# Reordered steady-state schedule on four engines, with the second layernorm's bias step moved between engines and the skip and attention matmuls separated

A Trainium2 kernel in raw Bass, reviewed for correctness before it was run.

## The reference

~~~python
import numpy as np
import jax
import jax.numpy as jnp
def _softmax(x, axis=-1):
    return jax.nn.softmax(x, axis=axis)
def _gelu(x):
    return jax.nn.gelu(x, approximate=True)
def _silu(x):
    return jax.nn.silu(x)
def _sigmoid(x):
    return jax.nn.sigmoid(x)
def _layernorm(x, axis=-1, eps=1e-05):
    m = jnp.mean(x, axis=axis, keepdims=True)
    v = jnp.var(x, axis=axis, keepdims=True)
    return (x - m) / jnp.sqrt(v + eps)
def _scatter_add(tgt, idx, src, axis=0):
    return tgt.at[idx].add(src)
def _segment_sum(src, seg, n):
    return jax.ops.segment_sum(src, seg, n)
kernel_name = 'mk_xattn_ffn_d1_seqx_r4_925c16'
def setup_inputs(seed: int=0):
    np.random.seed(seed)
    _w = jnp.asarray
    def _rec_inputs():
        import jax
        import jax.numpy as jnp
        _rk = jax.random.key(seed)
        x = -0.0003929 + 0.9999 * jax.random.normal(jax.random.fold_in(_rk, 1), (32, 128, 1024), jnp.float32)
        _lenS = 128 - jax.random.randint(jax.random.fold_in(_rk, 7), (32,), 0, max(1, 128 // 4) + 1, jnp.int32)
        _lenS2 = 128 - jax.random.randint(jax.random.fold_in(_rk, 8), (32,), 0, max(1, 128 // 4) + 1, jnp.int32)
        _ctx_1024P = jax.random.normal(jax.random.fold_in(_rk, 11), (32, 16, 256), jnp.float32)
        _ctx_1024c = jax.random.dirichlet(jax.random.fold_in(_rk, 511), 0.3 * jnp.ones((16,), jnp.float32), (32, 128))
        _ctx_1024t = jnp.einsum('bsk,bkd->bsd', _ctx_1024c, _ctx_1024P)
        _ctx_1024t = _ctx_1024t * jax.lax.rsqrt(jnp.mean(jnp.square(_ctx_1024t)) + 1e-12) * 0.953939
        ctx_1024 = -1.39393e-06 + 0.999914 * (_ctx_1024t + 0.3 * jax.random.normal(jax.random.fold_in(_rk, 611), (32, 128, 256), jnp.float32))
        return (x, ctx_1024)
    x, ctx_1024 = _rec_inputs()
    def _L0_xattn_setup():
        import jax, jax.numpy as jnp
        import numpy as np
        import math
        DIM_V = 128
        key = jax.random.key(seed)
        k1, k2, k3, k4, k5, k6 = jax.random.split(key, 6)
        B, C, N, M = (8, DIM_V, 1024, 256)
        pcd_up = jax.random.normal(k1, (B, C, N), dtype=jnp.float32)
        pcd_down = jax.random.normal(k2, (B, C, M), dtype=jnp.float32)
        s = 1.0 / math.sqrt(C)
        Wq = jax.random.normal(k3, (C, C), dtype=jnp.float32) * s
        Wk = jax.random.normal(k4, (C, C), dtype=jnp.float32) * s
        Wv = jax.random.normal(k5, (C, C), dtype=jnp.float32) * s
        Wskip = jax.random.normal(k6, (C, C), dtype=jnp.float32) * s
        return {'pcd_up': pcd_up, 'pcd_down': pcd_down, 'Wq': Wq, 'Wk': Wk, 'Wv': Wv, 'Wskip': Wskip}
    _L0_xattn_all = _L0_xattn_setup()
    _L0_xattn_in = {k: v for k, v in _L0_xattn_all.items() if k in ('Wq', 'Wk', 'Wv', 'Wskip')}
    del _L0_xattn_all
    def _L0_ffn_setup():
        import jax, jax.numpy as jnp
        import numpy as np
        B, S, IN, OUT = (4, 512, 1024, 1024)
        def _dequant_weight(qweight, scales, zeros):
            low = qweight & 15
            high = qweight >> 4 & 15
            w_int = jnp.stack([low, high], axis=1).reshape(-1, qweight.shape[1])
            zp = jnp.round(zeros / scales)
            return (w_int.astype(jnp.float32) - zp.T) * scales.T
        key = jax.random.key(seed)
        k_x, k_q, k_s, k_z, k_b = jax.random.split(key, 5)
        x = jax.random.normal(k_x, (B, S, IN), dtype=jnp.float32)
        qweight = jax.random.randint(k_q, (IN // 2, OUT), 0, 64, dtype=jnp.int32)
        scales = jax.random.uniform(k_s, (OUT, 1), minval=0.01, maxval=0.05, dtype=jnp.float32)
        zeros = jax.random.normal(k_z, (OUT, 1), dtype=jnp.float32) * 0.1
        bias = jax.random.normal(k_b, (OUT,), dtype=jnp.float32) * 0.02
        return {'x': x, 'qweight': qweight, 'scales': scales, 'zeros': zeros, 'bias': bias}
    _L0_ffn_all = _L0_ffn_setup()
    _L0_ffn_in = {k: v for k, v in _L0_ffn_all.items() if k in ('qweight', 'scales', 'zeros', 'bias')}
    del _L0_ffn_all
    return {'x': x, 'ctx_1024': ctx_1024, 'L0_xattn_Wq': _L0_xattn_in['Wq'], 'L0_xattn_Wk': _L0_xattn_in['Wk'], 'L0_xattn_Wv': _L0_xattn_in['Wv'], 'L0_xattn_Wskip': _L0_xattn_in['Wskip'], 'L0_ffn_qweight': _L0_ffn_in['qweight'], 'L0_ffn_scales': _L0_ffn_in['scales'], 'L0_ffn_zeros': _L0_ffn_in['zeros'], 'L0_ffn_bias': _L0_ffn_in['bias']}
def reference(x, ctx_1024, L0_xattn_Wq, L0_xattn_Wk, L0_xattn_Wv, L0_xattn_Wskip, L0_ffn_qweight, L0_ffn_scales, L0_ffn_zeros, L0_ffn_bias):
    import jax
    import jax.numpy as jnp
    def _L0_xattn_ref(pcd_up, pcd_down, Wq, Wk, Wv, Wskip):
        import jax, jax.numpy as jnp
        import numpy as np
        import math
        DIM_V = 128
        q = jnp.einsum('oc,bcn->bon', Wq, pcd_up)
        k = jnp.einsum('oc,bcm->bom', Wk, pcd_down)
        v = jnp.einsum('oc,bcm->bom', Wv, pcd_down)
        C = q.shape[1]
        scale = jnp.sqrt(jnp.asarray(C, dtype=q.dtype))
        energy = jnp.einsum('bcn,bcm->bnm', q, k) / scale
        attention = jax.nn.softmax(energy, axis=-1)
        x = jnp.einsum('bnm,bcm->bcn', attention, v)
        skip = jnp.einsum('oc,bcn->bon', Wskip, pcd_up)
        return skip + x
    def _L0_ffn_ref(x, qweight, scales, zeros, bias):
        import jax, jax.numpy as jnp
        import numpy as np
        B, S, IN, OUT = (4, 512, 1024, 1024)
        def _dequant_weight(qweight, scales, zeros):
            low = qweight & 15
            high = qweight >> 4 & 15
            w_int = jnp.stack([low, high], axis=1).reshape(-1, qweight.shape[1])
            zp = jnp.round(zeros / scales)
            return (w_int.astype(jnp.float32) - zp.T) * scales.T
        w = _dequant_weight(qweight, scales, zeros)
        y = jnp.einsum('bsi,io->bso', x.astype(jnp.float32), w) + bias
        return y.astype(x.dtype)
    x = x + _L0_xattn_ref(_layernorm(x, axis=-1), ctx_1024, L0_xattn_Wq, L0_xattn_Wk, L0_xattn_Wv, L0_xattn_Wskip)
    x = x + _L0_ffn_ref(_layernorm(x, axis=-1), L0_ffn_qweight, L0_ffn_scales, L0_ffn_zeros, L0_ffn_bias)
    return x
_drawn_inputs = setup_inputs
def setup_inputs(seed=0):
    import zlib
    import numpy as np
    out = dict(_drawn_inputs(seed))
    spreads = {}
    factors = {'L0_ffn_zeros': 8.0, 'L0_ffn_bias': 8.0}
    for name, (base, spread) in spreads.items():
        noise = np.random.default_rng([zlib.crc32(name.encode()), seed]).standard_normal(out[name].shape)
        drawn = base * np.exp(spread * noise) if base else spread * noise
        out[name] = jnp.asarray(drawn.astype(out[name].dtype))
    for name, factor in factors.items():
        out[name] = (out[name] * factor).astype(out[name].dtype)
    return out
~~~

## The kernel before

This version passed the check below.

Parts that the change does not touch are left out, as marked.

~~~python
import numpy as np
import concourse.bass as bass
from concourse import mybir
from contextlib import ExitStack
F32 = mybir.dt.float32
F32R = mybir.dt.float32r
F16 = mybir.dt.float16
BF16 = mybir.dt.bfloat16
I32 = mybir.dt.int32
ALU = mybir.AluOpType
ACT = mybir.ActivationFunctionType
AX = mybir.AxisListType
def xattn_ffn_program(nc, x, ctx_in, wq, wk, wv, wskip, qweight, scales, zeros, bias, out):
    B, C, N = x.shape
    M = ctx_in.shape[2]
    OUT = qweight.shape[1]
    P = nc.NUM_PARTITIONS
    HALF = 512
    HALVES = N // HALF
    NT = N // P
    MT = M // P
    CHUNKS = 4
    TPC = NT // CHUNKS
    KT = N // P
    QT = qweight.shape[0] // P
    ZT = OUT // P
    EPS = 1e-5
    XN_SCALE = 1024.0
    P_SCALE = 2.0 ** 14
    V_TOP = 2.0 ** 15
    TINY = 1e-10
    SM_SCALE = 1.0 / float(np.sqrt(np.float32(C)))
    ZERO, SCALE, RECIP, QUOT, SPLIT, PRODS, REM, TMP, WORK, TERMS = 0, 1, 2, 3, 4, 8, 12, 13, 14, 16
    PARTS, ROWS = 3, 16
    ROUND = float(2 ** 23)
    es = ExitStack()
    with es:
        def sb(name, shape, dt=F32):
            return es.enter_context(nc.sbuf_tensor("sb_" + name, shape, dt))
        def pb(name, shape, dt=F32):
            return es.enter_context(nc.psum_tensor("ps_" + name, shape, dt))
        def sem(name):
            return es.enter_context(nc.semaphore("s_" + name))
# ... lines 44 to 46 left out
        KEY, VAL, SKIP = range(3)
# ... lines 48 to 84 left out
        st1, st2 = (sb(n, [P, HALVES, 6]) for n in ("st1", "st2"))
        mv1, mv2 = (sb(n, [P, 2]) for n in ("mv1", "mv2"))
        rstd1 = sb("rstd1", [P, 2])
        ve1, ve2, rstd2, nb2, rs2 = (sb(n, [P, 1]) for n in ("ve1", "ve2", "rstd2", "nb2", "rs2"))
        ps_e = [pb(f"e{k}", [P, TPC, M]) for k in range(2)]
        ps_o = [pb(f"o{k}", [P, HALF]) for k in range(HALVES)]
# ... lines 91 to 104 left out
        xc_done, xchi_done, xclo_done = (sem(n) for n in ("xc", "xchi", "xclo"))
        amax_done, kv_done, t_step, kvhi_done, kvlo_done = (sem(n) for n in ("amax", "kv", "t_step", "kvhi", "kvlo"))
        scores_done, max_done, exp_done = sems("scores", CHUNKS), sems("max", CHUNKS), sems("exp", CHUNKS)
        rsum_done, norm_done = sems("rsum", CHUNKS), sems("norm", CHUNKS)
        phi_done, plo_done, pt_loaded = sems("phi", HALVES), sems("plo", HALVES), sems("pt_loaded", HALVES)
        attn_done, x1_done = sems("attn", HALVES), sems("x1", HALVES)
        st2_done, mv2_done, ve2_done, rstd2_done = (sem(n) for n in ("st2", "mv2", "ve2", "rstd2"))
        nb2_done, xn_done, xnhi_done, xnlo_done = (sem(n) for n in ("nb2", "xn", "xnhi", "xnlo"))
        last_lo_done, last_hi_loaded = sem("last_lo"), sem("last_hi_loaded")
        rs_step, rs_done = sem("rs_step"), sem("rs")
# ... lines 115 to 202 left out
        def _(pool):
# ... lines 204 to 216 left out
            def write_out(c, h):
# ... lines 218 to 221 left out
                pool.tensor_tensor(o_sb[:, c % 2, cols], prod[:, h, :], x1[:, c % 3, cols],
                                   ALU.add).then_inc(out_done[h], 1)
            def normalise(b, j):
                pool.wait_ge(rsum_done[j], b + 1)
                for t in range(TPC):
                    last = pool.tensor_scalar(prob[:, j, t, :], prob[:, j, t, :], rsum[:, j, t:t + 1], P_SCALE,
                                              ALU.mult, ALU.mult)
                last.then_inc(norm_done[j], 1)
            def inverse_std1(m):
                pool.wait_ge(ve1_done, m + 1)
                if ran(m, 2):
                    pool.wait_ge(kvlo_done, m - 1)
                pool.tensor_tensor(rstd1[:, m % 2:m % 2 + 1], ve1[:, :], neg_half[:, :],
                                   ALU.pow).then_inc(rstd1_done, 1)
            def centred_lo(n, h):
                if h == 0:
                    pool.wait_ge(xchi_done, n)
                cols = slice(h * HALF, (h + 1) * HALF)
                pool.tensor_tensor(xc_lo[:, n % 3, cols], xc[:, cols], xc_hi[:, n % 3, cols].bitcast(F32),
                                   ALU.subtract).then_inc(xclo_done, 1)
            def inverse_std2(a):
                pool.wait_ge(ve2_done, a + 1)
                if ran(a, 1):
                    pool.wait_ge(xn_done, a)
                pool.tensor_tensor(rstd2[:, :], ve2[:, :], neg_half[:, :], ALU.pow).then_inc(rstd2_done, 1)
                pool.wait_ge(rstd2_done, a + 1)
                pool.tensor_scalar(nb2[:, :], mv2[:, 0:1], rstd2[:, :], -1.0, ALU.mult,
                                   ALU.mult).then_inc(nb2_done, 1)
            def split_row_sum(a):
                part = xn_lo[:, KT, :].bitcast(BF16)
                pool.wait_ge(xn_done, a + 1)
                if a == 0:
                    pool.wait_ge(seed_made, 4)
                else:
                    pool.wait_ge(xnt_loaded[(a - 1) % 2], nth(a - 1, 2, 32))
                pool.tensor_copy(part[:, 0:3], rs2[:, 0:1].broadcast_to((P, 3))).then_inc(rs_step, 1)
                pool.wait_ge(rs_step, 3 * a + 1)
                pool.tensor_tensor(rs_rest[:, :], rs2[:, :], part[:, 0:1], ALU.subtract).then_inc(rs_step, 1)
                pool.wait_ge(rs_step, 3 * a + 2)
                pool.tensor_copy(part[:, 3:5], rs_rest[:, 0:1].broadcast_to((P, 2))).then_inc(rs_step, 1)
                pool.wait_ge(rs_step, 3 * a + 3)
                pool.tensor_tensor(part[:, 5:6], rs_rest[:, :], part[:, 3:4], ALU.subtract).then_inc(rs_done, 1)
            def xn_low(a):
                pool.wait_ge(xnhi_done, a + 1)
                for k in (0, KT // 2) if a < B - 1 else (0,):
                    last = pool.tensor_tensor(xn_lo[:, k:k + KT // 2, :], xn[:, k:k + KT // 2, :],
                                              xn_hi[:, k:k + KT // 2, :], ALU.subtract)
                last.then_inc(xnlo_done, 1)
            zp_count = [0]
            def link(ins):
                zp_count[0] += 1
                ins.then_inc(zp_step, 1)
                pool.wait_ge(zp_step, zp_count[0])
            def zp(k, n=1):
                return zp_sb[:, k:k + n, :]
            def split(hi, lo, v, tmp):
                link(pool.tensor_scalar(tmp, v, 4097.0, None, ALU.mult))
                link(pool.tensor_tensor(hi, tmp, v, ALU.subtract))
                link(pool.tensor_tensor(hi, tmp, hi, ALU.subtract))
                link(pool.tensor_tensor(lo, v, hi, ALU.subtract))
            def zero_point_quotient():
                pool.wait_ge(zs_loaded, 48)
                split(zp(SPLIT + 2), zp(SPLIT + 3), zp(SCALE), zp(TMP))
                pool.wait_ge(recip_done, 1)
                link(pool.tensor_tensor(zp(QUOT), zp(ZERO), zp(RECIP), ALU.mult))
                split(zp(SPLIT), zp(SPLIT + 1), zp(QUOT), zp(TMP))
            def zero_point_remainder():
                link(pool.tensor_tensor(zp(PRODS, 4).rearrange("p (u v) t -> p u v t", v=2),
                                        zp(SPLIT, 2).unsqueeze(2).broadcast_to((P, 2, 2, ZT)),
                                        zp(SPLIT + 2, 2).unsqueeze(1).broadcast_to((P, 2, 2, ZT)), ALU.mult))
                for k in range(4):
                    link(pool.tensor_tensor(zp(REM), zp(REM if k else ZERO), zp(PRODS + k), ALU.subtract))
                link(pool.tensor_tensor(zp(TMP), zp(REM), zp(RECIP), ALU.mult))
                link(pool.tensor_tensor(zp(QUOT), zp(QUOT), zp(TMP), ALU.add))
            def zero_point_rounding():
                size, sign, small = zp(WORK), zp(WORK + 1), zp(TMP)
                link(pool.tensor_scalar(sign, zp(QUOT), 0.0, 2.0, ALU.is_ge, ALU.mult))
                link(pool.tensor_scalar(sign, sign, 1.0, None, ALU.subtract))
                link(pool.tensor_tensor(size, zp(QUOT), sign, ALU.mult))
                link(pool.tensor_scalar(small, size, ROUND, None, ALU.is_lt))
                link(pool.tensor_scalar(size, size, ROUND, None, ALU.add))
                link(pool.tensor_scalar(size, size, ROUND, None, ALU.subtract))
                link(pool.tensor_tensor(size, size, sign, ALU.mult))
                link(pool.tensor_tensor(size, size, zp(QUOT), ALU.subtract))
                link(pool.tensor_tensor(size, size, small, ALU.mult))
                link(pool.tensor_tensor(zp(QUOT), zp(QUOT), size, ALU.add))
            def seed_sources():
                link(pool.tensor_scalar(zp(TERMS), zp(QUOT), -1.0 / XN_SCALE, None, ALU.mult))
                link(pool.tensor_tensor(zp(TERMS + 1), bias_sb[:, :].unsqueeze(1), zp(RECIP), ALU.mult))
                part = [term_parts[:, k, :, :] for k in range(PARTS)]
                link(pool.tensor_copy(part[0], zp(TERMS, 2)))
# ... lines 313 to 318 left out
            def run_in():
                inverse_std1(0)
                zero_point_quotient()
                inverse_std1(1)
                normalise(0, 0)
                normalise(0, 1)
                centred_lo(1, 0)
                normalise(0, 2)
                centred_lo(1, 1)
                normalise(0, 3)
                zero_point_remainder()
                inverse_std1(2)
                normalise(1, 0)
                centred_lo(2, 0)
                normalise(1, 1)
                centred_lo(2, 1)
                zero_point_rounding()
                inverse_std1(3)
                normalise(1, 2)
                normalise(1, 3)
                inverse_std2(0)
                seed_sources()
                split_row_sum(0)
                xn_low(0)
            def step(t):
                m, n, b, a, q, c = t + 2, t + 1, t, t - 1, t - 2, t - 3
                if 0 <= c < B - 1:
                    write_out(c, 1)
                if ran(b):
                    normalise(b, 0)
                if ran(m):
                    inverse_std1(m)
                if ran(n):
                    centred_lo(n, 0)
                if ran(b):
                    normalise(b, 1)
                    normalise(b, 2)
                if ran(n):
                    centred_lo(n, 1)
                if ran(a):
                    inverse_std2(a)
                if ran(b):
                    normalise(b, 3)
                if ran(q) and a < B - 1:
                    write_out(q, 0)
                if ran(a):
                    split_row_sum(a)
                    xn_low(a)
                if ran(q) and a >= B - 1:
                    write_out(q, 0)
            run_in()
            run_steps(step, 2)
        @block.scalar
        def _(act):
            for dst, src in ((wk_sb, wk), (wq_sb, wq)):
                act.dma_start(dst[:, :], src).then_inc(wkq_loaded, 16)
            for dst, src in ((zp_sb[:, ZERO, :], zeros), (zp_sb[:, SCALE, :], scales), (bias_sb[:, :], bias)):
                act.dma_start(dst, src.rearrange("a (p t) -> (a p) t", t=ZT)).then_inc(zs_loaded, 16)
            def keep_projections():
                act.wait_ge(proj_done, 2)
                for k in (VAL, SKIP):
                    act.activation(proj[:, k, :], ps_m[:, (k - VAL) * C:(k - VAL + 1) * C], ACT.Copy,
                                   scale=(1.0, -1.0)[k - VAL]).then_inc(proj_kept, 1)
            def centre(n):
                act.wait_ge(mv1_done, n + 1)
                if ran(n, 1):
                    act.wait_ge(xclo_done, HALVES * n)
                act.activation(xc[:, :], x_sb[:, n % 4, :], ACT.Identity, bias=mv1[:, 0:1],
# ... lines 387 to 412 left out
            def values_hi(n):
# ... lines 414 to 418 left out
                act.activation(v_hi[:, n % 3, :], ps_kv[:, M:2 * M], ACT.Copy,
                               scale=v_scale[:, :]).then_inc(kvhi_done, 1)
            def exps(b, j):
                act.wait_ge(max_done[j], b + 1)
# ... lines 423 to 427 left out
                done.then_inc(exp_done[j], 1)
            def probs_hi(b, h):
                act.wait_ge(norm_done[2 * h], b + 1)
                act.wait_ge(norm_done[2 * h + 1], b + 1)
# ... lines 432 to 436 left out
            def apply_norm2(a):
                act.wait_ge(nb2_done, a + 1)
                if ran(a, 1):
                    act.wait_ge(xnlo_done, a)
                    act.wait_ge(rs_done, a)
                act.activation(xn[:, :, :].rearrange("c (t e) r -> c t e r", e=2),
                               x1[:, a % 3, :].rearrange("c (t r e) -> c t e r", e=2, r=P),
                               ACT.Identity, bias=nb2[:, :], scale=rstd2[:, :],
                               accum_out=rs2[:, :]).then_inc(xn_done, 1)
            def xn_high(a):
                act.wait_ge(xn_done, a + 1)
                if ran(a, 1):
                    act.wait_ge(xnt_loaded[(a - 1) % 2], nth(a - 1, 2, 32))
# ... lines 450 to 455 left out
            def run_in():
# ... lines 457 to 466 left out
                exps(0, 2)
                probs_hi(0, 0)
                exps(0, 3)
                values_hi(0)
                exps(1, 0)
                probs_hi(0, 1)
                centre(2)
                exps(1, 1)
                centred_hi(2)
                values_hi(1)
                unpack(0)
                exps(1, 2)
                probs_hi(1, 0)
                exps(1, 3)
                unpack(1)
                keys_hi(2)
                values_hi(2)
                probs_hi(1, 1)
                apply_norm2(0)
                xn_high(0)
            def step(t):
                n, b, a = t + 1, t, t - 1
                if ran(n):
                    centre(n)
                if ran(b):
                    exps(b, 0)
                if ran(n):
                    keys_hi(n)
                    values_hi(n)
                    centred_hi(n)
                if ran(b):
                    exps(b, 1)
                if t == 2:
                    unpack(2)
                if ran(b):
                    exps(b, 2)
                    probs_hi(b, 0)
                if t == 2:
                    unpack(3)
                if ran(b):
                    exps(b, 3)
                if ran(a):
                    apply_norm2(a)
                if ran(b):
                    probs_hi(b, 1)
                if ran(a):
                    xn_high(a)
            run_in()
            run_steps(step, 2)
        @block.vector
        def _(dve):
            def scale_weights():
                dve.wait_ge(wvs_loaded, 32)
                dve.tensor_reduce(wsum[:, :], wv_sb[:, :], AX.X, ALU.add,
                                  apply_absolute_value=True).then_inc(w_step, 1)
                dve.wait_ge(w_step, 1)
                dve.tensor_scalar(wmax[:, :], wsum[:, :], TINY, None, ALU.max).then_inc(w_step, 1)
                dve.wait_ge(w_step, 2)
                dve.reciprocal(rw[:, :], wmax[:, :]).then_inc(w_step, 1)
                dve.tensor_scalar(w_inv[:, :], wmax[:, :], 1.0 / P_SCALE, None, ALU.mult).then_inc(w_step, 1)
                dve.wait_ge(w_step, 4)
                for w in (wv_sb, wskip_sb):
                    dve.tensor_scalar(w[:, :], w[:, :], rw[:, :], None, ALU.mult).then_inc(w_scaled, 1)
            def stats1(m, h):
                if h == 0:
# ... lines 532 to 535 left out
            def aggregate1(m):
# ... lines 537 to 539 left out
                dve.bn_aggr(mv1[:, :], st1[:, :, :]).then_inc(mv1_done, 1)
            def variance1(m):
                dve.wait_ge(mv1_done, m + 1)
                if ran(m, 1):
                    dve.wait_ge(rstd1_done, m)
                dve.tensor_scalar(ve1[:, :], mv1[:, 1:2], EPS, 1.0, ALU.add, ALU.mult).then_inc(ve1_done, 1)
            def context_max(m):
                dve.wait_ge(ctx_loaded[m % 2], nth(m, 2))
                if ran(m, 2):
                    dve.wait_ge(kv_done, m - 1)
                dve.tensor_reduce(amax[:, m % 2:m % 2 + 1], ctx_sb[:, m % 2, :], AX.X, ALU.max,
                                  apply_absolute_value=True).then_inc(amax_done, 1)
            def value_scale(n):
                dve.wait_ge(kv_done, n + 1)
                dve.tensor_scalar(t_scale[:, :], ps_m[:, HALF - 1:HALF], TINY, 1.0 / V_TOP, ALU.max,
                                  ALU.mult).then_inc(t_step, 1)
                dve.wait_ge(t_step, 4 * n + 1)
                dve.reciprocal(v_scale[:, :], t_scale[:, :]).then_inc(t_step, 1)
                dve.tensor_scalar(o_scale[:, n % 3:n % 3 + 1], t_scale[:, :], w_inv[:, :], None,
                                  ALU.mult).then_inc(t_step, 1)
                dve.wait_ge(t_step, 4 * n + 3)
                dve.wait_ge(rstd1_done, n + 1)
                dve.tensor_scalar(sk_scale[:, :], v_scale[:, :], rstd1[:, n % 2:n % 2 + 1], P_SCALE, ALU.mult,
                                  ALU.mult).then_inc(t_step, 1)
            def keep_key():
                dve.wait_ge(key_done, 1)
                dve.tensor_scalar(proj[:, KEY, :], ps_o[0][:, 0:C], -SM_SCALE, None, ALU.mult).then_inc(key_kept, 1)
            def first_centred_lo(h):
                cols = slice(h * HALF, (h + 1) * HALF)
                dve.wait_ge(xchi0_done, h + 1)
                dve.tensor_tensor(xc_lo[:, 0, cols], xc[:, cols], xc_hi[:, 0, cols].bitcast(F32),
                                  ALU.subtract).then_inc(xclo_done, 1)
            def keys_lo(n):
                src = (ps_o[1], ps_y[0], ps_kv)[min(n, 2)]
                if n == 2:
                    dve.wait_ge(kvhi_done, 3)
                dve.wait_ge(khi_done, n + 1)
                dve.scalar_tensor_tensor(k_lo[:, n % 2, :], src[:, 0:M], rstd1[:, n % 2:n % 2 + 1],
                                         k_hi[:, n % 2, :].bitcast(F32), ALU.mult, ALU.subtract).then_inc(klo_done, 1)
            def values_lo(n):
                dve.wait_ge(kvhi_done, n + 1)
                dve.scalar_tensor_tensor(wsk_lo[:, n % 3, :], proj[:, SKIP, :], sk_scale[:, :],
                                         wsk_hi[:, n % 3, :].bitcast(F32), ALU.mult, ALU.subtract)
                dve.scalar_tensor_tensor(v_lo[:, n % 3, :], ps_kv[:, M:2 * M], v_scale[:, :],
                                         v_hi[:, n % 3, :], ALU.mult, ALU.subtract).then_inc(kvlo_done, 1)
            def row_max(b, j):
                dve.wait_ge(scores_done[j], b + 1)
                dve.tensor_reduce(neg_max[:, j, :], ps_e[j % 2][:, :, :], AX.X, ALU.max,
                                  negate=True).then_inc(max_done[j], 1)
            def invert(b, j):
                dve.wait_ge(exp_done[j], b + 1)
                dve.reciprocal(rsum[:, j, :], esum[:, j, :]).then_inc(rsum_done[j], 1)
            def probs_lo(b, h):
                dve.wait_ge(phi_done[h], b + 1)
                dve.tensor_tensor(p_lo[:, h, :, :].rearrange("n k (t m) -> n k t m", m=P),
                                  prob[:, 2 * h:2 * h + 2, :, :].rearrange("n j t (k m) -> n k (j t) m", m=P),
                                  p_hi[:, h, :, :].rearrange("n k (t m) -> n k t m", m=P),
                                  ALU.subtract).then_inc(plo_done[h], 1)
            def residual(a, h):
                cols = slice(h * HALF, (h + 1) * HALF)
                dve.wait_ge(attn_done[h], a + 1)
                if ran(a, 3) and h == 0:
                    dve.wait_ge(out_done[1], a - 2)
                dve.scalar_tensor_tensor(x1[:, a % 3, cols], ps_o[h][:, :], o_scale[:, a % 3:a % 3 + 1],
                                         x_sb[:, a % 4, cols], ALU.mult, ALU.add).then_inc(x1_done[h], 1)
            def stats2(a, h):
                dve.wait_ge(x1_done[h], a + 1)
                last = dve.bn_stats(st2[:, h, :], x1[:, a % 3, h * HALF:(h + 1) * HALF])
                if h == HALVES - 1:
                    last.then_inc(st2_done, 1)
            def aggregate2(a):
                dve.wait_ge(st2_done, a + 1)
                if ran(a, 1):
                    dve.wait_ge(nb2_done, a)
                dve.bn_aggr(mv2[:, :], st2[:, :, :]).then_inc(mv2_done, 1)
                dve.wait_ge(mv2_done, a + 1)
                dve.tensor_scalar(ve2[:, :], mv2[:, 1:2], EPS, XN_SCALE ** -2, ALU.add,
                                  ALU.mult).then_inc(ve2_done, 1)
            def scale_product(q, h):
                dve.wait_ge(y_done[h], q + 1)
                if ran(q, 1):
                    dve.wait_ge(out_done[h], q)
                elif h == 0:
                    dve.wait_ge(row_loaded, 16)
                dve.tensor_tensor(prod[:, h, :], ps_y[h][:, :], scale_row[:, h * HALF:(h + 1) * HALF],
                                  ALU.mult).then_inc(prod_done[h], 1)
            def last_low():
                dve.wait_ge(xnhi_done, B)
                dve.tensor_tensor(xn_lo[:, KT // 2:KT, :], xn[:, KT // 2:, :], xn_hi[:, KT // 2:, :],
                                  ALU.subtract).then_inc(last_lo_done, 1)
            def last_out():
                cols = slice(HALF, 2 * HALF)
                dve.wait_ge(prod_done[1], B)
                dve.wait_ge(stored[(B - 1) % 2], nth(B - 3, 2, 32))
                dve.tensor_tensor(o_sb[:, (B - 1) % 2, cols], prod[:, 1, :], x1[:, (B - 1) % 3, cols],
                                  ALU.add).then_inc(out_done[1], 1)
            def nibbles(k):
                dve.wait_ge(q_loaded[k], 16)
                if k >= 2:
                    dve.wait_ge(wf_done, k - 1)
                dve.tensor_scalar(nib_sb[:, k % 2, :], q_sb[:, k, :], 15, None, ALU.bitwise_and)
                dve.tensor_scalar(q_sb[:, k, :], q_sb[:, k, :], 4, 15, ALU.logical_shift_right,
                                  ALU.bitwise_and).then_inc(nib_done, 1)
            def scale_inverse():
# ... lines 644 to 650 left out
            def run_in():
                stats1(0, 0)
                stats1(0, 1)
                aggregate1(0)
                variance1(0)
                keep_key()
                context_max(0)
                scale_weights()
                first_centred_lo(0)
                keys_lo(0)
                first_centred_lo(1)
                scale_inverse()
                stats1(1, 0)
                stats1(1, 1)
                aggregate1(1)
                row_max(0, 0)
                variance1(1)
                context_max(1)
                row_max(0, 1)
                invert(0, 0)
                value_scale(0)
                invert(0, 1)
                keys_lo(1)
                row_max(0, 2)
                row_max(0, 3)
                invert(0, 2)
                stats1(2, 0)
                probs_lo(0, 0)
                invert(0, 3)
                row_max(1, 0)
                stats1(2, 1)
                aggregate1(2)
                values_lo(0)
                variance1(2)
                row_max(1, 1)
                probs_lo(0, 1)
                invert(1, 0)
                value_scale(1)
                nibbles(0)
                residual(0, 0)
                invert(1, 1)
                context_max(2)
                values_lo(1)
                row_max(1, 2)
                row_max(1, 3)
                stats2(0, 0)
                nibbles(1)
                invert(1, 2)
                stats1(3, 0)
                stats1(3, 1)
                aggregate1(3)
                variance1(3)
                value_scale(2)
                residual(0, 1)
                probs_lo(1, 0)
                invert(1, 3)
                stats2(0, 1)
                aggregate2(0)
                keys_lo(2)
                values_lo(2)
                context_max(3)
                nibbles(2)
                probs_lo(1, 1)
            def step(t):
                m, n, b, a, q, c = t + 2, t + 1, t, t - 1, t - 2, t - 3
                if ran(c):
                    scale_product(c, 1)
                if c == B - 1:
                    last_out()
                if ran(b):
                    row_max(b, 0)
                if ran(n):
                    value_scale(n)
                if t == 2:
                    nibbles(3)
                if ran(m):
                    stats1(m, 0)
                    stats1(m, 1)
                    aggregate1(m)
                if ran(b):
                    invert(b, 0)
                if ran(m):
                    variance1(m)
                if ran(a):
                    residual(a, 0)
                if ran(b):
                    row_max(b, 1)
                    row_max(b, 2)
                if t == 2:
                    seed_rows()
                if ran(a):
                    stats2(a, 0)
                if ran(b):
                    invert(b, 1)
                if ran(n):
                    keys_lo(n)
                    values_lo(n)
                if ran(b):
                    invert(b, 2)
                if ran(a):
                    residual(a, 1)
                if ran(b):
                    row_max(b, 3)
                if ran(a):
                    stats2(a, 1)
                    aggregate2(a)
                if ran(b):
                    invert(b, 3)
                    probs_lo(b, 0)
                if ran(m):
                    context_max(m)
                if ran(q):
                    scale_product(q, 0)
                if a == B - 1:
                    last_low()
                if ran(b):
                    probs_lo(b, 1)
            run_in()
            run_steps(step, 2)
        @block.tensor
        def _(pe):
            HI_LO = ((0, 0), (0, 1), (1, 0))
            wsk_p, xc_p, k_p, v_p = (wsk_hi, wsk_lo), (xc_hi, xc_lo), (k_hi, k_lo), (v_hi, v_lo)
            pt_p, xnt_p = (pt_hi, pt_lo), (xnt_hi, xnt_lo)
            pe.wait_ge(wkq_loaded, 32)
            pe.matmul(ps_o[0][:, 0:C], wk_sb[:, :], wq_sb[:, :], start=True, stop=True).then_inc(key_done, 1)
            pe.wait_ge(key_kept, 1)
            pe.wait_ge(ctx_loaded[0], 16)
            pe.matmul(ps_o[1][:, 0:M], proj[:, KEY, :], ctx_sb[:, 0, :], start=True, stop=True).then_inc(k0_done, 1)
            pe.wait_ge(ident_made, 2)
            pe.wait_ge(w_scaled, 2)
            pe.transpose(ps_m[:, 0:C], wv_sb[:, :], ident[:, :]).then_inc(proj_done, 1)
            pe.transpose(ps_m[:, C:2 * C], wskip_sb[:, :], ident[:, :]).then_inc(proj_done, 1)
            def turn_seed_rows():
# ... lines 785 to 789 left out
                last.then_inc(rows_turned, 1)
            def scores(b, j):
                if j == 0:
                    pe.wait_ge(klo_done, b + 1)
                if j % (CHUNKS // HALVES) == 0:
                    pe.wait_ge(xclo_done, HALVES * b + 1 + j // (CHUNKS // HALVES))
                if j >= 2:
                    pe.wait_ge(exp_done[j - 2], b + 1)
                elif ran(b, 1):
                    pe.wait_ge(exp_done[j + 2], b)
                for t in range(TPC):
                    cols = slice((j * TPC + t) * P, (j * TPC + t + 1) * P)
                    for i, (s, m) in enumerate(HI_LO):
                        last = pe.matmul(ps_e[j % 2][:, t, :], xc_p[s][:, b % 3, cols], k_p[m][:, b % 2, :],
                                         start=i == 0, stop=i == 2)
                last.then_inc(scores_done[j], 1)
            def keys_values(n):
                pe.wait_ge(ctx_loaded[n % 2], nth(n, 2))
                pe.wait_ge(amax_done, n + 1)
                if ran(n, 1):
                    pe.wait_ge(kvlo_done, n)
                pe.matmul(ps_m[:, HALF - 1:HALF], ones[:, :], amax[:, n % 2:n % 2 + 1], start=True, stop=True)
                if n > 1:
                    pe.matmul(ps_kv[:, 0:M], proj[:, KEY, :], ctx_sb[:, n % 2, :], start=True, stop=True)
                for t in range(MT):
                    last = pe.matmul(ps_kv[:, M + t * P:M + (t + 1) * P], ctx_sb[:, n % 2, t * P:(t + 1) * P],
                                     proj[:, VAL, :], start=True, stop=True)
                last.then_inc(kv_done, 1)
            def second_keys():
                pe.wait_ge(ctx_loaded[1], 16)
                pe.matmul(ps_y[0][:, 0:M], proj[:, KEY, :], ctx_sb[:, 1, :], start=True, stop=True).then_inc(k1_done, 1)
            def skip_attend(a, h):
                cols = slice(h * HALF, (h + 1) * HALF)
                if ran(a, 1):
                    pe.wait_ge(x1_done[h], a)
                for i, (s, m) in enumerate(HI_LO):
                    pe.matmul(ps_o[h][:, :], wsk_p[s][:, a % 3, :], xc_p[m][:, a % 3, cols], start=i == 0, stop=False)
                pe.wait_ge(pt_loaded[h], 32 * (a + 1))
                for k in range(MT):
                    for i, (s, m) in enumerate(HI_LO):
                        last = pe.matmul(ps_o[h][:, :], v_p[s][:, a % 3, k * P:(k + 1) * P], pt_p[m][:, h, k, :],
                                         start=False, stop=k == MT - 1 and i == 2)
                last.then_inc(attn_done[h], 1)
            def ffn_product(q, h, s, kt):
                pe.matmul(ps_y[h][:, :], xnt_p[s][:, q % 2, kt, :], wf[:, kt, h * HALF:(h + 1) * HALF],
                          start=kt == 0 and s == 0, stop=False)
            def ffn_terms(q, h):
                pe.matmul(ps_y[h][:, :], xnt_lo[:, q % 2, KT, :].bitcast(BF16), seed_w[:, h * HALF:(h + 1) * HALF],
                          start=False, stop=True).then_inc(y_done[h], 1)
            def ffn_ready(q, h):
                if ran(q, 1):
                    pe.wait_ge(prod_done[h], q)
                else:
                    pe.wait_ge(rows_done, 1)
            def ffn(q, h):
                par = q % 2
                if h == 0:
                    pe.wait_ge(xnt_loaded[par], nth(q, 2, 32))
                ffn_ready(q, h)
                for kt in range(KT):
                    if q == 0 and h == 0 and kt % 2 == 0:
                        pe.wait_ge(wf_done, kt // 2 + 1)
                    for s in range(2):
                        ffn_product(q, h, s, kt)
                ffn_terms(q, h)
            def last_ffn():
                q = B - 1
                for s in range(2):
                    if s == 0:
                        pe.wait_ge(last_hi_loaded, 16)
                    else:
                        pe.wait_ge(xnt_loaded[q % 2], nth(q, 2, 32) - 16)
                    for h in range(HALVES):
                        if s == 0:
                            ffn_ready(q, h)
                        for kt in range(KT):
                            ffn_product(q, h, s, kt)
                        if s == 1:
                            ffn_terms(q, h)
            def run_in():
                scores(0, 0)
                scores(0, 1)
                pe.wait_ge(proj_kept, 2)
                keys_values(0)
                second_keys()
                scores(0, 2)
                scores(0, 3)
                scores(1, 0)
                scores(1, 1)
                keys_values(1)
                skip_attend(0, 0)
                scores(1, 2)
                scores(1, 3)
                keys_values(2)
                skip_attend(0, 1)
            def step(t):
                n, b, a, q = t + 1, t, t - 1, t - 2
                if ran(b):
                    scores(b, 0)
                if ran(n):
                    keys_values(n)
                if ran(a):
                    skip_attend(a, 0)
                if t == 2:
                    turn_seed_rows()
                if ran(b):
                    scores(b, 1)
                    scores(b, 2)
                if ran(a):
                    skip_attend(a, 1)
                if ran(b):
                    scores(b, 3)
                if q == B - 1:
                    last_ffn()
                elif ran(q):
                    ffn(q, 0)
                    ffn(q, 1)
            run_in()
            run_steps(step, 2)
_INS = ["x", "ctx_1024", "L0_xattn_Wq", "L0_xattn_Wk", "L0_xattn_Wv", "L0_xattn_Wskip",
        "L0_ffn_qweight", "L0_ffn_scales", "L0_ffn_zeros", "L0_ffn_bias"]
def kernel(**inputs):
    import concourse.bacc as bacc
    from concourse.bass_utils import run_bass_kernel_spmd
    nc = bacc.Bacc("TRN2", target_bir_lowering=False, num_devices=1)
    arrays, args = {}, []
    for name in _INS:
        a = np.ascontiguousarray(inputs[name])
        if name in ("L0_ffn_scales", "L0_ffn_zeros", "L0_ffn_bias"):
            a = a.reshape(1, -1)
        arrays[f"in_{name}_dram"] = a
        args.append(nc.dram_tensor(f"in_{name}_dram", a.shape, mybir.dt.from_np(a.dtype), kind="ExternalInput").ap())
    shape = inputs["x"].shape
    out = nc.dram_tensor("out_dram", shape, mybir.dt.float32, kind="ExternalOutput").ap()
    xattn_ffn_program(nc, *args, out)
    r = run_bass_kernel_spmd(nc, [arrays], core_ids=[0])
    return r.results[0]["out_dram"]
~~~

## The change

The change shortens the critical path of each batch step. The second layernorm's `-mean * rstd` moves from the Pool queue to the Vector queue, so Pool no longer waits on its own `pow`. The skip matmuls of both halves are issued while the transposed probabilities are still loading, and the attention matmuls follow `scores(b, 1)`. Vector, Scalar and Pool work is reordered so that key and value splitting, the residuals and the first half of the probabilities finish earlier.

~~~diff
--- before.py
+++ after.py
@@ -243,11 +243,8 @@
                 pool.wait_ge(ve2_done, a + 1)
                 if ran(a, 1):
                     pool.wait_ge(xn_done, a)
                 pool.tensor_tensor(rstd2[:, :], ve2[:, :], neg_half[:, :], ALU.pow).then_inc(rstd2_done, 1)
-                pool.wait_ge(rstd2_done, a + 1)
-                pool.tensor_scalar(nb2[:, :], mv2[:, 0:1], rstd2[:, :], -1.0, ALU.mult,
-                                   ALU.mult).then_inc(nb2_done, 1)
             def split_row_sum(a):
                 part = xn_lo[:, KT, :].bitcast(BF16)
                 pool.wait_ge(xn_done, a + 1)
                 if a == 0:
@@ -351,14 +348,14 @@
                 if ran(n):
                     centred_lo(n, 0)
                 if ran(b):
                     normalise(b, 1)
-                    normalise(b, 2)
                 if ran(n):
                     centred_lo(n, 1)
                 if ran(a):
                     inverse_std2(a)
                 if ran(b):
+                    normalise(b, 2)
                     normalise(b, 3)
                 if ran(q) and a < B - 1:
                     write_out(q, 0)
                 if ran(a):
@@ -492,16 +489,17 @@
                     exps(b, 0)
                 if ran(n):
                     keys_hi(n)
                     values_hi(n)
+                if ran(n):
                     centred_hi(n)
                 if ran(b):
                     exps(b, 1)
                 if t == 2:
                     unpack(2)
                 if ran(b):
+                    probs_hi(b, 0)
                     exps(b, 2)
-                    probs_hi(b, 0)
                 if t == 2:
                     unpack(3)
                 if ran(b):
                     exps(b, 3)
@@ -570,10 +568,10 @@
                 dve.tensor_tensor(xc_lo[:, 0, cols], xc[:, cols], xc_hi[:, 0, cols].bitcast(F32),
                                   ALU.subtract).then_inc(xclo_done, 1)
             def keys_lo(n):
                 src = (ps_o[1], ps_y[0], ps_kv)[min(n, 2)]
-                if n == 2:
-                    dve.wait_ge(kvhi_done, 3)
+                if n >= 2:
+                    dve.wait_ge(kvhi_done, n + 1)
                 dve.wait_ge(khi_done, n + 1)
                 dve.scalar_tensor_tensor(k_lo[:, n % 2, :], src[:, 0:M], rstd1[:, n % 2:n % 2 + 1],
                                          k_hi[:, n % 2, :].bitcast(F32), ALU.mult, ALU.subtract).then_inc(klo_done, 1)
             def values_lo(n):
@@ -614,8 +612,14 @@
                 dve.bn_aggr(mv2[:, :], st2[:, :, :]).then_inc(mv2_done, 1)
                 dve.wait_ge(mv2_done, a + 1)
                 dve.tensor_scalar(ve2[:, :], mv2[:, 1:2], EPS, XN_SCALE ** -2, ALU.add,
                                   ALU.mult).then_inc(ve2_done, 1)
+            def negated_mean2(a):
+                dve.wait_ge(rstd2_done, a + 1)
+                if ran(a, 1):
+                    dve.wait_ge(xn_done, a)
+                dve.tensor_scalar(nb2[:, :], mv2[:, 0:1], rstd2[:, :], -1.0, ALU.mult,
+                                  ALU.mult).then_inc(nb2_done, 1)
             def scale_product(q, h):
                 dve.wait_ge(y_done[h], q + 1)
                 if ran(q, 1):
                     dve.wait_ge(out_done[h], q)
@@ -706,8 +710,9 @@
                 invert(1, 3)
                 stats2(0, 1)
                 aggregate2(0)
                 keys_lo(2)
+                negated_mean2(0)
                 values_lo(2)
                 context_max(3)
                 nibbles(2)
                 probs_lo(1, 1)
@@ -724,40 +729,41 @@
                 if t == 2:
                     nibbles(3)
                 if ran(m):
                     stats1(m, 0)
+                if ran(m):
                     stats1(m, 1)
                     aggregate1(m)
+                    variance1(m)
+                if ran(n):
+                    keys_lo(n)
                 if ran(b):
                     invert(b, 0)
-                if ran(m):
-                    variance1(m)
+                    row_max(b, 1)
+                if ran(n):
+                    values_lo(n)
                 if ran(a):
                     residual(a, 0)
                 if ran(b):
-                    row_max(b, 1)
+                    invert(b, 1)
+                if ran(a):
+                    stats2(a, 0)
+                    residual(a, 1)
+                if ran(b):
                     row_max(b, 2)
                 if t == 2:
                     seed_rows()
                 if ran(a):
-                    stats2(a, 0)
-                if ran(b):
-                    invert(b, 1)
-                if ran(n):
-                    keys_lo(n)
-                    values_lo(n)
-                if ran(b):
-                    invert(b, 2)
-                if ran(a):
-                    residual(a, 1)
-                if ran(b):
-                    row_max(b, 3)
-                if ran(a):
                     stats2(a, 1)
                     aggregate2(a)
                 if ran(b):
+                    row_max(b, 3)
+                    invert(b, 2)
+                if ran(a):
+                    negated_mean2(a)
+                if ran(b):
+                    probs_lo(b, 0)
                     invert(b, 3)
-                    probs_lo(b, 0)
                 if ran(m):
                     context_max(m)
                 if ran(q):
                     scale_product(q, 0)
@@ -817,14 +823,15 @@
                 last.then_inc(kv_done, 1)
             def second_keys():
                 pe.wait_ge(ctx_loaded[1], 16)
                 pe.matmul(ps_y[0][:, 0:M], proj[:, KEY, :], ctx_sb[:, 1, :], start=True, stop=True).then_inc(k1_done, 1)
-            def skip_attend(a, h):
+            def skip(a, h):
                 cols = slice(h * HALF, (h + 1) * HALF)
                 if ran(a, 1):
                     pe.wait_ge(x1_done[h], a)
                 for i, (s, m) in enumerate(HI_LO):
                     pe.matmul(ps_o[h][:, :], wsk_p[s][:, a % 3, :], xc_p[m][:, a % 3, cols], start=i == 0, stop=False)
+            def attend(a, h):
                 pe.wait_ge(pt_loaded[h], 32 * (a + 1))
                 for k in range(MT):
                     for i, (s, m) in enumerate(HI_LO):
                         last = pe.matmul(ps_o[h][:, :], v_p[s][:, a % 3, k * P:(k + 1) * P], pt_p[m][:, h, k, :],
@@ -876,29 +883,33 @@
                 scores(0, 3)
                 scores(1, 0)
                 scores(1, 1)
                 keys_values(1)
-                skip_attend(0, 0)
+                skip(0, 0)
+                attend(0, 0)
                 scores(1, 2)
                 scores(1, 3)
                 keys_values(2)
-                skip_attend(0, 1)
+                skip(0, 1)
+                attend(0, 1)
             def step(t):
                 n, b, a, q = t + 1, t, t - 1, t - 2
                 if ran(b):
                     scores(b, 0)
                 if ran(n):
                     keys_values(n)
                 if ran(a):
-                    skip_attend(a, 0)
+                    skip(a, 0)
+                    skip(a, 1)
+                if ran(b):
+                    scores(b, 1)
                 if t == 2:
                     turn_seed_rows()
-                if ran(b):
-                    scores(b, 1)
+                if ran(a):
+                    attend(a, 0)
+                    attend(a, 1)
+                if ran(b):
                     scores(b, 2)
-                if ran(a):
-                    skip_attend(a, 1)
-                if ran(b):
                     scores(b, 3)
                 if q == B - 1:
                     last_ffn()
                 elif ran(q):
~~~

## The check

The check is the build for the chip, then a run in the instruction-level simulator with its race detector on. The run must end, and the outputs must be finite and agree with the reference within bounds. The ways it can end:

A. it passes
B. a data race: two accesses to the same memory (SBUF, PSUM or DRAM) that nothing orders, a PSUM bank conflict among them
C. a semaphore race: a wait that different increments can meet, or an increment or clear that is not ordered with a wait and can change what the wait sees
D. deadlock or hang: instructions wait on each other for ever, whether the build finds the cycle, the simulator stops, or the run times out
E. NaN or inf turns up in an output or on the way
F. wrong values: finite, but they differ from the reference by more than the check allows
G. a read of memory that was never written or still holds another tile's data, or an access out of bounds
H. the build refuses the kernel: no space, an operand or instruction that the hardware rules do not allow, or a check of the builder such as low-precision accumulation
I. the chip stops the program with an error

## The review, before the run

Notation for step t: n=t+1, b=t, a=t-1, q=t-2. The Sync block and parts of the Scalar block are not shown, so their waits are inferred.

**Second layernorm scalars.**
- `nb2`: `negated_mean2(a)` waits `rstd2_done >= a+1`. It then waits `xn_done >= a`, so `apply_norm2(a-1)` has finished reading the old `nb2`.
- `rstd2`: Pool rewrites it only after `xn_done >= a`. That implies `nb2_done >= a`, so Vector's earlier read is finished too. Scalar reads it after `nb2_done`, which follows Vector's wait on Pool.
- `mv2`, `ve2`: `aggregate2(a)` waits `nb2_done >= a`. That increment follows a wait for `rstd2_done >= a`, so Pool has finished reading `ve2`.
- Each of `rstd2_done` and `nb2_done` has one incrementing engine and rises once per batch. The run-in includes `negated_mean2(0)`, so step 2 finds `nb2_done = 1`.

**Run-in deadlock.** `negated_mean2(0)` blocks Vector on `inverse_std2(0)`. Pool reaches that after `normalise(1, 3)` and `inverse_std1(3)`. These need `invert(1, 3)`, `variance1(3)` and `values_lo(1)`, all earlier in Vector's order. `keys_lo(2)` needs `values_hi(2)`, which Scalar runs before `apply_norm2(0)`. There is no cycle.

**Steady-state cycle.**
- `keys_lo(n)` needs `values_hi(n)`, which needs `row_max(b, 0)` and `value_scale(n)`. Both are earlier on Vector.
- `row_max(b, 1)` needs `scores(b, 1)`. That sits behind both skips, which wait `x1_done[h] >= a` from step t-1.
- `residual(a, h)` needs `attend(a, h)`, which needs `pt_loaded[h]` for batch a, produced in step t-1.
- `probs_hi(b, 0)` needs `normalise(b, 1)`, hence `invert(b, 1)`. None of these needs `exps(b, 2)`.
- `negated_mean2(a)` needs `inverse_std2(a)`, which Pool now runs before `normalise(b, 2)`.
- `apply_norm2(a)` comes after `exps(b, 3)`. Its producer does not wait for the later `invert(b, 3)`.

**PSUM.**
- `keys_lo` moved ahead of `invert(b, 1)`, which used to imply that Scalar had left `ps_kv`. The widened `if n >= 2: dve.wait_ge(kvhi_done, n + 1)` replaces that ordering.
- PE rewrites `ps_kv` only after `kvlo_done`, and `values_lo` still follows `keys_lo`.
- `ps_o[0]` and `ps_o[1]` now hold open groups together. Each is 512 fp32, one full bank, so one group's `start` cannot clear the other's written bits. The PSUM page of the Trainium skill limits that clearing to one 2 KiB bank.
- `scores(b, 1)` writes `ps_e[1]`, another bank.
- `turn_seed_rows` now lies between skip and attend. The `rows_done` wait in `ffn_ready` points to `ps_y`. It could not have used `ps_o[1]` before, because `skip_attend(1, 1)` had no wait for the row read.

**Buffers reused earlier.**
- `k_lo[n%2]` was last read by `scores(a, 3)`. `row_max(b, 0)` proves that is done, since PE runs in order.
- `v_lo[n%3]` was last read by `attend(a-1, 1)` and `wsk_lo[n%3]` by `skip(a-1, 1)`, which both precede `scores(b, 0)` on PE. The same wait covers them.
- `p_hi` half 0 may not be overwritten before batch a's transpose DMA ends. Even without the hidden wait, `invert(b, 1)` follows `residual(a, 0)`, which follows `attend(a, 0)`, which waited on `pt_loaded[0]`. Half 1 is covered the same way through `residual(a, 1)`.
- `x1[a%3]`: the `out_done[1] >= a-2` wait in half 0 still precedes both residuals.
- `prob`, `esum`, `neg_max`: every `row_max(b, j)` still follows all step t-1 inverts and `probs_lo`.
- `rstd1`: `inverse_std1(m)` waits `kvlo_done >= m-1`, still after `keys_lo(m-2)`.

**Tail.** At t=32 no `keys_values` runs. `skip(31, 0)` is ordered after `values_lo(31)` by `x1_done[0] >= 31`, which Vector raises one step later. `negated_mean2(31)` runs under `ran(a)`.

**Numerics and operands.** `nb2` has the same formula, and accumulation order within each group is unchanged.

**Least trusted place.** The unseen Sync queue order against `attend(a, 1)` moving before `scores(b, 2)`. No producer of a likely Sync wait was found that newly depends on later work.

Chances: A 88%, B 5%, C 1%, D 4%, E 0.3%, F 1%, G 0.3%, H 0.3%, I 0.1%.

Forecast: A

## The result

The version passed the check.

## An earlier try

An earlier version of this change failed with a data race:

~~~text
PsumBankConflict: PSUM bank conflict (core 0): DVE READ(ps_kv) and the earlier Activation READ(ps_kv) both use PSUM bank 4, partitions 0-31, and nothing orders them: the earlier instruction is Activation instruction #55 and engine DVE is only synchronized with Activation instructions through #53. Two engines may not access one 2048-byte PSUM bank within the same 32-partition quadrant at the same time, reads included and whether or not their bytes overlap (here partitions 0-127 on Activation and 0-127 on DVE): the bank is one single-ported RAM per partition and the hardware does not arbitrate. On trn2 the NEFF runs to completion and NRT reports TRAINIUM_NC_ERROR_TYPE_PSUM_COLLISION (NRT_EXEC_COMPLETED_WITH_ERR, code 1004), a colliding read can return corrupted data and a colliding Activation or DVE write is mostly dropped; measured for every pairing of a PE write, an Activation read or write and a DVE read or write in one block, clean across quadrants and across banks. Order the two with a semaphore wait, or put them on different banks. (neuron-cc's scheduler fences such pairs, in a pass concourse does not run; Tile serializes the accesses to each PSUM bank.)
[cut]
~~~

From that version to this one:

~~~diff
--- before.py
+++ after.py
@@ -563,20 +563,20 @@
                 dve.wait_ge(key_done, 1)
                 dve.tensor_scalar(proj[:, KEY, :], ps_o[0][:, 0:C], -SM_SCALE, None, ALU.mult).then_inc(key_kept, 1)
             def first_centred_lo(h):
                 cols = slice(h * HALF, (h + 1) * HALF)
                 dve.wait_ge(xchi0_done, h + 1)
                 dve.tensor_tensor(xc_lo[:, 0, cols], xc[:, cols], xc_hi[:, 0, cols].bitcast(F32),
                                   ALU.subtract).then_inc(xclo_done, 1)
             def keys_lo(n):
                 src = (ps_o[1], ps_y[0], ps_kv)[min(n, 2)]
-                if n == 2:
-                    dve.wait_ge(kvhi_done, 3)
+                if n >= 2:
+                    dve.wait_ge(kvhi_done, n + 1)
                 dve.wait_ge(khi_done, n + 1)
                 dve.scalar_tensor_tensor(k_lo[:, n % 2, :], src[:, 0:M], rstd1[:, n % 2:n % 2 + 1],
                                          k_hi[:, n % 2, :].bitcast(F32), ALU.mult, ALU.subtract).then_inc(klo_done, 1)
             def values_lo(n):
                 dve.wait_ge(kvhi_done, n + 1)
                 dve.scalar_tensor_tensor(wsk_lo[:, n % 3, :], proj[:, SKIP, :], sk_scale[:, :],
                                          wsk_hi[:, n % 3, :].bitcast(F32), ALU.mult, ALU.subtract)
                 dve.scalar_tensor_tensor(v_lo[:, n % 3, :], ps_kv[:, M:2 * M], v_scale[:, :],
                                          v_hi[:, n % 3, :], ALU.mult, ALU.subtract).then_inc(kvlo_done, 1)
~~~

## Which parts matter

Each of these was run through the same check:

- the change without its part at lines 247 to 355 (from `pool.wait_ge(rstd2_done, a + 1)`) of the kernel before: failed with a data race ("RaceCondition: Single-core race (core 0) / WRITE(sb_nb2) without proper synchronization with prior op WRITE(sb_nb2) which is DVE instruction #78, but this WRITE is only synchronized with DVE instructions through #76. / Prior Instruction I-3898 : DVE TensorScalarPtr wait:S[s_rstd2]>=1 out=[dt.float32@sb_nb2_set:[[1, 128], [1, 1]]] in=[dt.float32@sb_mv2_set:[[2, 128], [1, 1]], dt.float32@sb_rstd2_set:[[1, 128], [1, 1]], -1] op0=AluOpType.mult reverse0=False op1=AluOpType.mult reverse1=False apply_transpose=False is_tensor_scalar_addr=False is_scalar_tensor")
- the change without its part at lines 361 to 503 (from `normalise(b, 3)`) of the kernel before: deadlocked ("DeadlockException: Deadlock detected! / simulate(): machine quiescent with 28 timeline(s) still parked — deadlock: /   core 0 I-106: parked on SemWait { wait: SyncWait { sync_type: semaphore, id: 170, ant_name: Some("s_phi1"), wait_mode: sem_ge_imm, wait_value: Some(3), wait_reg: None }, receive_overhead_ns: 0 }")

## Why

**`ps_kv` bank.** This is the decisive place. `ps_kv` is read through column `2 * M` = 512 fp32, a full 2 KiB bank. Scalar reads it in `values_hi(n)`, and for n >= 2 Vector reads it in `keys_lo(n)`.

In the kernel before, `keys_lo(n)` came after `invert(b, 1)`, which waits `exp_done[1]`. Scalar runs `exps(b, 1)` after `values_hi(n)`, so Scalar's read was over. The change moves `keys_lo(n)` above `invert(b, 0)`. What is left, `khi_done`, is a signal from the keys step, and Scalar runs `values_hi(n)` after `keys_hi(n)`.

The earlier try still had `if n == 2:` and failed: "DVE READ(ps_kv) and the earlier Activation READ(ps_kv) both use PSUM bank 4". The only difference to this version is `if n >= 2:` with `dve.wait_ge(kvhi_done, n + 1)`. `values_hi` increments `kvhi_done` on its `v_hi` activation, which reads `ps_kv`. The pass shows that this wait suffices and closes no cycle.

**One writer for `nb2`.** `negated_mean2` on Vector is safe because Pool's copy is gone. With lines 247 to 355 left unchanged, both engines write `nb2`, and the run failed with a write against a write.

The prior write is I-3898, with `S[s_rstd2]>=1`. Since a + 1 = 1, it is `negated_mean2(0)`. The later write is synchronized with Vector only through #76, and the prior write is #78. In the run-in, one instruction of `keys_lo(2)` lies between the `ve2` write and `negated_mean2(0)`. So #76 fits the `ve2` write that Pool awaits in `inverse_std2(0)`.

In this version Pool's `inverse_std2` writes `rstd2` and no longer `nb2`. Vector waits `rstd2_done >= a + 1`, and Scalar waits `nb2_done >= a + 1`.

**`normalise(b, 2)` exactly once per step.** By line count, the part at 247 to 355 ends with the deletion of `normalise(b, 2)`. The part at 361 to 503 begins with its insertion below `inverse_std2(a)`. Leaving out only the second part therefore removes the call from every step.

The run-in raises `norm_done[2]` to 2 with `normalise(0, 2)` and `normalise(1, 2)`. In Scalar's step, `probs_hi(2, 1)` waits `norm_done[2] >= 3`, and nothing raises it again. That call is what would have carried `phi_done[1]` to 3.

On Vector, `probs_lo(2, 1)`, the last call of its step, waits `phi_done[1] >= 3`. So Vector waits for Scalar, and Scalar waits for a Pool call that does not exist. The message names a wait on `s_phi1` with value 3, as this predicts. Which engine issued I-106 is not settled.

That run also restored Scalar's old order of `exps(b, 2)` and `probs_hi(b, 0)`. It does not show whether that move is needed.

**Position of `negated_mean2(a)`.** In the step, Pool runs `normalise(b, 1)`, then `inverse_std2(a)`, then `normalise(b, 3)`. Vector runs `invert(b, 1)`, then `negated_mean2(a)`, then `invert(b, 3)`. Pool's path to `rstd2_done` therefore needs no later Vector call. By the code, placing `inverse_std2(a)` after `normalise(b, 3)` would make the two engines wait for each other; not run.

**Two open groups on PE.** `skip(a, 0)` and `skip(a, 1)` leave `ps_o[0]` and `ps_o[1]` open together. Each is `[P, HALF]`, 512 fp32, one bank. Sharing a bank would let one group's `start` clear the other's bits; not run.

**Not settled.** No run isolates the Vector reordering, the PE split or the Scalar move. The Sync order is left out above, so its freedom from cycles rests on the pass alone.

## On a chip

No run on a chip and no timing is shown, so whether the new order is faster is open, as are any faults that only hardware timing brings out. The conflict of the earlier try would matter there: the tool message and the skill's PSUM page both say that the hardware does not arbitrate such accesses and that colliding reads can return wrong data.

## The review in hindsight

The forecast was right. The deciding step was on `ps_kv`: "`keys_lo` moved ahead of `invert(b, 1)`, which used to imply that Scalar had left `ps_kv`. The widened `if n >= 2: dve.wait_ge(kvhi_done, n + 1)` replaces that ordering." The earlier try, which lacks exactly that widening, failed with the conflict this sentence implies.

On `nb2` the review established who writes, who reads and that `nb2_done` "rises once per batch". The run that kept Pool's copy failed on just that buffer.

There is one thin place. The review uses the new position of `normalise(b, 2)` ("which Pool now runs before `normalise(b, 2)`") but does not state that the call still occurs once per step and that `norm_done[2]` rises by one. The run without the second part shows what that count protects. The diff shows one deletion and one insertion, so the conclusion stands.

Naming the Sync queue as least trusted was fair. No run above turned up a fault there.

## What to carry to other kernels

When a read of PSUM moves earlier on its engine, list what the waits it used to follow had proved about other engines, and add a direct wait for whatever is lost. Two reads of one bank in the same 32-partition quadrant by two engines count as a conflict when nothing orders them. When a step moves to another engine, check that the old copy is gone, since a semaphore that releases two writers on different engines does not order them against each other. When a call moves within a step, count its increments per trip again, because a dropped call can appear as a deadlock on a semaphore further down the chain.
